# A change to a kernel

A Trainium2 kernel in raw Bass. Each change is traced through the code before it is run; then its result is given, and at the end why.

## The inputs

The reference program's inputs, by name, type and shape:

~~~text
x: float32 [3327, 64]
adj: float32 [3327, 3327]
L0_gnn_W: float32 [128, 64]
L0_gnn_b: float32 [64]
L1_gnn_t: float32 [1]
L1_gnn_B: float32 [64, 64]
L1_gnn_W1: float32 [65, 128]
L1_gnn_b1: float32 [128]
L1_gnn_W2: float32 [128, 64]
L1_gnn_b2: float32 [64]
L2_gnn_weight: float32 [64, 64]
L2_gnn_bias: float32 [64]
L3_gnn_weight: float32 [64, 64]
L3_gnn_bias: float32 [64]
~~~

## The kernel

This version passes the check below. Parts that the changes do not touch are left out, as marked.

~~~python
import concourse.bass as bass
from concourse import mybir
from contextlib import ExitStack
N = 3327
D = 64
HID = 128
P = 128
NB = 26
NP = NB * P
NC = NB // 2
CW = 2 * P
TURNS = 7
KN = 6
NW = D + 1
SPL = 3 * D
EXB = 38
UB = (8, 6)
UO = (0, 8)
UT = (2, 8)
HORIZON = 100
EDGE = 16384.0
MIN_NORM = 1e-15
LN_FLOOR = 2.0 ** -63
TANH_CLIP = 1.0 - 168 * 2.0 ** -24
EPS = 1e-05
L2_EPS = 1e-12
NORM_FLOOR = 2.0 ** -22
def gnn_stack(nc, x, adj_cols, adj_mask, w_self, w_neigh, b0, t1, bt1, w11, b11, w12, b12,
              w_hyp, b_hyp, w_dec, b_dec, out):
    fp32, bf16, i16 = mybir.dt.float32, mybir.dt.bfloat16, mybir.dt.int16
    ALU, ACT = mybir.AluOpType, mybir.ActivationFunctionType
    AX = mybir.AxisListType.X
    ctx = ExitStack()
    with ctx:
        cursor = [(nc.sbuf_base + 63) // 64 * 64]
        def place(name, shape, dt=fp32):
            n = 1
            for s in shape[1:]:
                n *= s
            at = cursor[0]
            cursor[0] = at + (n * mybir.dt.size(dt) + 31) // 32 * 32
            return nc.alloc_sbuf_tensor_at(name, shape, dt, offset=at)
        def sem(name):
            return ctx.enter_context(nc.semaphore(name))
        ident = place("ident", [P, P])
        counts = place("counts", [P, NB, NB], bf16)
        deg = place("deg", [P, NB])
        base = place("base", [P, NB, D])
# ... lines 49 to 84 left out
        zero_row = place("zero_row", [1, 512], bf16)
        ident16 = place("ident16", [P, P], bf16)
        order = place("order", [P, P], bf16)
        row_quad = place("row_quad", [P, 2, 4, D])
# ... lines 89 to 97 left out
        UW = [n * P for n in UB]
# ... lines 99 to 113 left out
        behind3 = cursor[0]
        adj4 = [place("adj4_0", [P, NB * CW], bf16)]
        assert cursor[0] <= nc.sbuf_usable_end, cursor
        cursor[0] = late
        adj4.append(place("adj4_1", [P, NB * CW], bf16))
        w_exp = [place(f"w_exp{k}", [P, NB, CW], i16) for k in range(2)]
        o_buf = place("o_buf", [P, 2, 2, D])
# ... lines 121 to 125 left out
        lo = ctx.enter_context(nc.psum_tensor("lo", [P, 2048], fp32))
        hi = ctx.enter_context(nc.psum_tensor("hi", [P, 2048], fp32))
        agg = lo[:, :].rearrange("p (b n) -> p b n", b=4)
        tp = hi[:, 0:512]
        mm = hi[:, 512:1024]
        ux = hi[:, 1024:1536].rearrange("p (b n) -> p b n", b=2)
        one = hi[:, 1536:2048]
        ux_bank = hi[:, 1024:1536]
        side_ps = [b.rearrange("p (b k n) -> p b k n", b=2, k=2) for b in (tp, mm)]
        dist_ps = hi[:, 0:1024]
        turn_ps = hi[:, 1024:2048].rearrange("p (k n) -> p k n", k=2)
        exp_ps = [hi[:, 0:1024], hi[:, 1024:2048]]
        def acc_at(j):
            return j * 72 + j // 7 * 8
# ... lines 140 to 183 left out
        dist_ready = sem("dist_ready")
        apart = sem("apart")
        prod_ready = sem("prod_ready")
        inv_ready = sem("inv_ready")
# ... lines 188 to 207 left out
        tanh3_ready = sem("tanh3_ready")
        adj4_loaded = [sem(f"adj4_loaded{k}") for k in range(2)]
        exps_made = [sem(f"exps_made{k}") for k in range(2)]
        exps_read = [sem(f"exps_read{k}") for k in range(2)]
# ... lines 212 to 215 left out
            def __init__(self, eng, s):
                self.eng, self.s, self.n, self.base = eng, s, 0, 0
            def __call__(self, ins):
                ins.then_inc(self.s, 1)
                self.n += 1
                self.eng.wait_ge(self.s, self.base + self.n)
            def go(self, ins):
                ins.then_inc(self.s, 1)
                self.n += 1
            def turn(self, start, index, steps):
                self.base, self.n = start + index * steps, 0
        def each_pair(eng, body):
            body(0, 0)
            body(1, 1)
            with eng.Fori(2, NC - 1, 2) as c:
                body(c, 0)
                body(c + 1, 1)
            body(NC - 1, 0)
        UNITS = 4 * NC
        QUADS = [(j, min(4, NB - j)) for j in range(0, NB, 4)]
        NQ = len(QUADS)
        NORMS_AT = NC - NQ
        GROUP = [(j, min(4, NB - j)) for j in range(0, NB, 4)]
        GROUPS = ((len(GROUP) + 1) // 2, len(GROUP) // 2)
        W_SHIFT = 128.0 * HORIZON - EDGE
        def wide(v, n=D):
            return v.unsqueeze(2).broadcast_to([P, v.shape[1], n])
        def pair(t, c):
            return t[:, bass.ds(2 * c, 2)]
# ... lines 245 to 266 left out
            def load_mask(i, r, u, s):
                if not isinstance(s, int) or s >= 1:
                    sp.wait_ge(tr_ready, 2 * (4 * s + 2 * r + u) - 6)
                    sp.wait_ge(dir_ready[u], 2 * s + r - 1)
                at = u * (UW[0] + 6 * P)
                sp.dma_start(mask[u][r][:, :], adj_mask[i, :, at:at + UW[u] + 6 * P]) \
                    .then_inc(mask_loaded[u][r], 16)
# ... lines 274 to 280 left out
            def send(c, q):
                sp.wait_ge(out_made, c + 1)
                sp.dma_start(pair(out, c), o_buf[:, q]).then_inc(out_sent[q], 16)
# ... lines 284 to 287 left out
        def _(pool):
            def load_adj(c, q):
                pool.dma_start(adj[:, c], adj_cols[c]).then_inc(adj_loaded[q], 16)
# ... lines 291 to 300 left out
            def next_adj(c, q):
                pool.wait_ge(adj_loaded[q], (c // 2) * 16)
                load_adj(c, q)
# ... lines 304 to 310 left out
            def residual(c):
                pool.wait_ge(ux_copied, c + 1)
                xb, u, parts, x2 = ux_in[:, :, 0:D], ux_in[:, :, D:2 * D], pair(xb_spl, c), pair(base, c)
                step.go(pool.tensor_copy(parts[:, :, 0:D], xb))
                step(pool.tensor_tensor(x2, xb, wide(deg[:, bass.ds(2 * c, 2)]), ALU.mult))
                step.go(pool.tensor_tensor(xb, xb, parts[:, :, 0:D], ALU.subtract))
                step(pool.tensor_tensor(x2, x_in[:, c % 3], x2, ALU.subtract))
                step(pool.tensor_copy(parts[:, :, D:2 * D], xb))
                step(pool.tensor_tensor(parts[:, :, 2 * D:SPL], xb, parts[:, :, D:2 * D], ALU.subtract))
                pool.tensor_tensor(x2, x2, u, ALU.add).then_inc(base_ready, 1)
            for c in range(NC):
                residual(c)
            pool.wait_ge(agg_ready, NC)
            step(pool.memset(ident16[:, :], 0.0))
            pool.affine_select(out=ident16[:, :], in_=ident16[:, :], compare_op=ALU.not_equal, fill=1.0,
                               base=0, pattern=[[-1, P]], channel_multiplier=1).then_inc(late_made, 1)
            step(pool.memset(order[:, :], 0.0))
# ... lines 328 to 336 left out
            def split_rows(c):
                pool.wait_ge(h2_ready, c + 1)
                v, rest, got = pair(h2, c), rows[:, :, 0:D], pair(parts, c)
                part = [got[:, :, k * D:(k + 1) * D] for k in range(TURNS)]
                step(pool.tensor_copy(part[5], v))
                step(pool.tensor_tensor(rest, v, part[5], ALU.subtract))
                step(pool.tensor_copy(part[6], rest))
                pool.tensor_tensor(part[4], rest, part[6], ALU.subtract).then_inc(parts_ready, 1)
                pool.wait_ge(parts_ready, c + 1)
# ... lines 346 to 351 left out
            def norm(t, k):
                if not isinstance(t, int) or t >= 2:
                    pool.wait_ge(atanh_ready, t - 1)
                pool.wait_ge(inv_ready, t + 1)
                pool.tensor_tensor(nrm[k % 2][:, :], dist[k % 2][:, :], gain[k][:, :], ALU.mult).then_inc(nrm_ready, 1)
            def twice_atanh(t, k):
                u = k % 2
                pool.wait_ge(logs_ready, t + 1)
                pool.tensor_tensor(atanh[u][:, :], atanh[u][:, :], nrm[u][:, :], ALU.subtract) \
                    .then_inc(atanh_ready, 1)
            def masked(s, r):
                t = 4 * s + 2 * r
                pool.wait_ge(gain_ready, t + 1)
                pool.wait_ge(mask_loaded[0][r], 16 * s + 16)
                if not isinstance(t, int) or t >= 2:
                    pool.wait_ge(dir_used, t - 1)
                pool.tensor_tensor(p_dir[0][:, :], gain[2 * r][:, :], mask[0][r][:, 0:UW[0]], ALU.mult) \
                    .then_inc(dir_ready[0], 1)
            def units(s):
                for k in range(4):
                    t = 4 * s + k
                    if not isinstance(t, int) or t >= 1:
                        norm(t - 1, (k - 1) % 4)
                    if not isinstance(t, int) or t >= 2:
                        twice_atanh(t - 2, (k - 2) % 4)
                    if k == 1 and (not isinstance(s, int) or s >= 1):
                        masked(s - 1, 1)
                    elif k == 3:
                        masked(s, 0)
            def load_adj4(c, q):
                pool.dma_start(adj4[q][:, :], adj_cols[c]).then_inc(adj4_loaded[q], 16)
            load_adj4(0, 0)
            units(0)
            with pool.Fori(1, NC) as s:
                units(s)
            norm(UNITS - 1, 3)
            twice_atanh(UNITS - 2, 2)
            masked(NC - 1, 1)
            twice_atanh(UNITS - 1, 3)
            pool.wait_ge(tr_used, UNITS)
            load_adj4(1, 1)
            step(pool.memset(later[:, :, :], 0.0))
# ... lines 394 to 399 left out
            def next_adj4(c, q):
                pool.wait_ge(exps_made[0], GROUPS[0] * (c - 1))
                pool.wait_ge(exps_made[1], GROUPS[1] * (c - 1))
                load_adj4(c, q)
# ... lines 404 to 408 left out
        def _(act):
            step = Chain(act, act_step)
            def root(n, dst, src):
                act.wait_ge(var_ready, n + 1)
                act.activation(dst, src, ACT.Sqrt).then_inc(root_ready, 1)
            def deviation(n, dst, src):
                act.wait_ge(var_ready, n + 1)
                act.activation(dst, src, ACT.Sqrt, scale=1.0 / D, bias=EPS).then_inc(root_ready, 1)
# ... lines 417 to 419 left out
            def copy_hT(c):
                act.wait_ge(turned, NQ + c + 1)
                act.activation(hT[0:D, :], tp[0:D, 0:CW], ACT.Copy).then_inc(hT_ready, 1)
            for i, (j, n) in enumerate(QUADS):
                act.wait_ge(turned, i + 1)
                if i >= 2:
                    act.wait_ge(z_ready, i - 1)
                act.activation(hT4[0:D, i % 2, 0:n * P], (tp, ux_bank)[i % 2][0:D, 0:n * P], ACT.Copy) \
                    .then_inc(hT_ready, 1)
            for k in range(NC + 1):
# ... lines 430 to 444 left out
            AHEAD = NC - 4
            def copy_parts(c):
                act.wait_ge(parts_ready, c + 1)
                got = pair(parts, c)
                for to, part in ((2, 5), (0, 6)):
                    ins = act.activation(got[:, :, to * D:(to + 2) * D].rearrange("p b (k d) -> p b k d", k=2),
                                         got[:, :, part * D:(part + 1) * D].unsqueeze(2)
                                         .broadcast_to([P, 2, 2, D]), ACT.Copy)
                ins.then_inc(parts_copied, 1)
# ... lines 454 to 457 left out
            def copy_own(c):
                act.wait_ge(parts_turned, c + 1)
                act.activation(pair(own, c).rearrange("p b k n -> p b (k n)"),
                               agg[:, c % 2 * 2:c % 2 * 2 + 2, 0:3 * P], ACT.Copy, scale=-2.0).then_inc(own_copied, 1)
            def copy_far_n(k):
                j, n = QUADS[k]
                act.wait_ge(norms_turned, k + 1)
                act.activation(far_n[:, j * P:(j + n) * P], ux_bank[0:KN, 0:n * P], ACT.Copy) \
                    .then_inc(far_n_copied, 1)
# ... lines 467 to 479 left out
            def inverse(t, k):
                act.wait_ge(prod_ready, t + 1)
                step(act.activation(gain[k][:, :], gain[k][:, :], ACT.Ln, bias=LN_FLOOR))
                act.activation(gain[k][:, :], gain[k][:, :], ACT.Exp, scale=-0.5).then_inc(inv_ready, 1)
            def logs(t, k):
                u = k % 2
                act.wait_ge(nrm_ready, t + 1)
                step(act.activation(nrm[u][:, :], nrm[u][:, :], ACT.Relu, scale=-1.0, bias=TANH_CLIP))
                if not isinstance(t, int) or t >= 2:
                    act.wait_ge(gain_ready, t - 1)
                act.activation(atanh[u][:, :], nrm[u][:, :], ACT.Ln, scale=-1.0, bias=1.0 + TANH_CLIP)
                act.activation(nrm[u][:, :], nrm[u][:, :], ACT.Ln, bias=1.0 - TANH_CLIP).then_inc(logs_ready, 1)
            def units(s):
                for r in range(2):
                    for u in range(2):
                        k = 2 * r + u
                        t = 4 * s + k
                        step.turn(act3, t, 2)
                        if isinstance(t, int) and t == 0:
                            step.n = 1
                        inverse(t, k)
                        if not isinstance(t, int) or t >= 1:
                            logs(t - 1, (k - 1) % 4)
            act3 = step.n - 1
            units(0)
            with act.Fori(1, NC) as s:
                units(s)
            step.turn(act3, UNITS, 2)
            step.n = 0
            logs(UNITS - 1, 3)
            def copy_feat(i):
                w = QUADS[i % NQ][1] * P
                act.wait_ge(quad_turned, i + 1)
                if i >= 2:
                    act.wait_ge(lin_ready, i - 1)
                act.activation(featT[:, i % 2, 0:w], (tp, ux_bank)[i % 2][0:D, 0:w], ACT.Copy) \
                    .then_inc(feat_ready, 1)
            for k, (j, n) in enumerate(QUADS):
                act.wait_ge(counts_turned, k + 1)
                act.activation(countsT[:, j * P:(j + n) * P], agg[0:NB, k % 2, 0:n * P], ACT.Copy) \
                    .then_inc(counts_copied, 1)
            for i in range(NQ):
                copy_feat(i)
            root(3 * NC + 1, pn[:, 6, :], pn[:, 5, :])
            act.wait_ge(nv_ready, 1)
            act.activation(pn[:, 7, :], pn[:, 6, :], ACT.Tanh).then_inc(tanh3_ready, 1)
            def group_weights(c, q, g):
                (j, n), k = GROUP[g], g % 2
                act.wait_ge(exps_made[k], GROUPS[k] * c + g // 2 + 1)
                if g == 0 and (not isinstance(c, int) or c >= 2):
                    act.wait_ge(agg_ready, 2 * NC + c - 1)
                act.activation(w_exp[q][:, j:j + n, :].rearrange("p j n -> p (j n)"),
                               exp_ps[k][:, 0:n * CW], ACT.Relu, bias=W_SHIFT).then_inc(exps_read[k], 1)
            for g in range(len(GROUP)):
                group_weights(0, 0, g)
            deviation(3 * NC + 2, pn[:, 2, :], pn[:, 3, :])
            for i in range(NQ, 2 * NQ):
                copy_feat(i)
            def weights(c, q):
                for g in range(0, len(GROUP), 2):
                    group_weights(c, q, g)
            weights(1, 1)
            with act.Fori(2, NC - 1, 2) as c:
                weights(c, 0)
                weights(c + 1, 1)
            weights(NC - 1, 0)
        @block.tensor
        def _(pe):
            pe.wait_ge(weights_loaded, 160)
            pe.wait_ge(consts_made, 2)
            pe.wait_ge(rows_made, 5)
            pe.matmul(one[:, 0:1], t_rows, t_one[:, :], start=True, stop=True).then_inc(bias_ps_ready, 1)
            def turn_pair(c):
                pe.wait_ge(h_ready, NQ + c + 1)
                pe.wait_ge(hT_ready, NQ + c)
                for b in range(2):
                    ins = pe.matmul(tp[0:D, b * P:(b + 1) * P], t_c[:, b, :], ident[:, :], start=True, stop=True)
                ins.then_inc(turned, 1)
            def turn_first(i):
                pe.wait_ge(h_ready, i + 1)
                if i >= 2:
                    pe.wait_ge(hT_ready, i - 1)
                for m in range(QUADS[i][1]):
                    ins = pe.transpose((tp, ux_bank)[i % 2][0:D, m * P:(m + 1) * P], h_quad[:, i % 2, m, :],
                                       ident[:, :])
                ins.then_inc(turned, 1)
            pe.wait_ge(bias_ready, 1)
            turn_first(0)
            for i in range(NQ):
                if i + 1 < NQ:
                    turn_first(i + 1)
                pe.wait_ge(hT_ready, i + 1)
                if i >= 2:
                    pe.wait_ge(z_split, i - 1)
                for m in range(QUADS[i][1]):
                    ins = pe.matmul((mm, one)[i % 2][:, m * P:(m + 1) * P], hT4[:, i % 2, m * P:(m + 1) * P],
                                    w0[:, :], start=True, stop=True)
                ins.then_inc(z_ready, 1)
            def gather(c, b, n, terms, width, first=0, last=NB):
                if b == 0 and first == 0 and n >= 2:
                    pe.wait_ge(agg_read, n - 1)
                for j in range(first, last):
                    ins = pe.matmul(agg[:, n % 2 * 2 + b, 0:width],
                                    adj[:, c, j * CW + b * P:j * CW + (b + 1) * P],
                                    terms[:, j, 0:width], start=(j == 0), stop=(j == NB - 1))
                if b == 1 and last == NB:
                    ins.then_inc(agg_ready, 1)
            EARLY = NC - 3
            pe.wait_ge(z_split, NQ)
            for k in range(NC + 2):
                c = k - 2
                if c >= 0:
                    turn_pair(c)
                if k < NC:
                    pe.wait_ge(adj_loaded[k % 2], (k // 2 + 1) * 16)
                    gather(k, 0, k, z_spl, SPL + NB)
                else:
                    pe.wait_ge(base_ready, EARLY)
                    gather(k - NC, 0, k, xb_spl, SPL, 0, 2 * EARLY)
                if c >= 0:
                    pe.wait_ge(hT_ready, NQ + c + 1)
                    if c >= 1:
                        pe.wait_ge(ux_copied, c)
                        pe.wait_ge(tanh_ready, c)
                    pe.matmul(mm[:, 0:CW], w1h[:, :], hT[0:D, :], start=True, stop=True).then_inc(hid_ready, 1)
                    for b in range(2):
                        pe.matmul(ux[:, b, 0:2 * D], hT[:, b * P:(b + 1) * P], w1u[:, :], start=b == 0, stop=False,
                                  skip_group_check=True)
                if k < NC:
                    gather(k, 1, k, z_spl, SPL + NB)
                else:
                    gather(k - NC, 1, k, xb_spl, SPL, 0, 2 * EARLY)
                if c >= 0:
                    pe.wait_ge(tanh_ready, c + 1)
                    for b in range(2):
                        ins = pe.matmul(ux[:, b, D:2 * D], hidT[:, b * P:(b + 1) * P], w1o[:, :],
                                        start=False, stop=b == 1, skip_group_check=True)
                    ins.then_inc(ux_ready, 1)
            pe.wait_ge(base_ready, NC)
            for c in range(NC):
                for b in range(2):
                    gather(c, b, NC + c, xb_spl, SPL, 2 * EARLY if c < 2 else 0)
            pe.wait_ge(late_made, 3)
            pe.wait_ge(agg_read, 2 * NC)
            def distances(s, r, u):
                t = 4 * s + 2 * r + u
                if t >= 1:
                    pe.wait_ge(apart, t)
                i = 2 * s + r
                for k, (w, v) in enumerate(((own[:, i, 0, :], far12), (own[:, i, 1, :], far12),
                                            (own[:, i, 2, :], far31), (own_n[:, i * P:(i + 1) * P], far_n))):
                    for at in range(0, UW[u], 512):
                        n = min(512, UW[u] - at)
                        col = s * CW + UO[u] * P + at
                        ins = pe.matmul(dist_ps[:, at:at + n], w, v[:, col:col + n], start=k == 0, stop=k == 3)
                ins.then_inc(dist_ready, 1)
            def turn_norms(k):
                j, n = QUADS[k]
                pe.wait_ge(norms_ready, 1)
                if k >= 1:
                    pe.wait_ge(far_n_copied, k)
                    pe.wait_ge(own_n_copied, k)
                for first, bank in ((0, ux_bank), (3, one)):
                    for m in range(n):
                        ins = pe.matmul(bank[0:KN, m * P:(m + 1) * P], norms[:, j + m, first:first + KN],
                                        ident16[:, :], start=True, stop=True)
                ins.then_inc(norms_turned, 1)
            for c in range(NC):
                pe.wait_ge(parts_ready, c + 1)
                pe.wait_ge(parts_copied, c + 1)
                if c >= 2:
                    pe.wait_ge(own_copied, c - 1)
                    pe.wait_ge(far_copied, c - 1)
                for b in range(2):
                    i = 2 * c + b
                    for k, first in enumerate((0, 2, 3)):
                        pe.matmul(agg[:, c % 2 * 2 + b, k * P:(k + 1) * P],
                                  parts[:, i, first * D:first * D + P], ident16[:, :], start=True, stop=True)
                    for k, first in enumerate((5, 4)):
                        ins = pe.matmul(side_ps[c % 2][:, b, k, :], parts[:, i, first * D:first * D + P],
                                        ident16[:, :], start=True, stop=True)
                ins.then_inc(parts_turned, 1)
                if c >= NORMS_AT:
                    turn_norms(c - NORMS_AT)
            pe.wait_ge(own_copied, NC)
            pe.wait_ge(far_copied, NC)
            pe.wait_ge(far_n_copied, NQ)
            pe.wait_ge(own_n_copied, NQ)
            distances(0, 0, 0)
            for k, (j, n) in enumerate(QUADS):
                pe.wait_ge(far_n_copied, k + 1)
                if k >= 4:
                    pe.wait_ge(row_copied[k % 2], (k - 4) // 2 + 1)
                pe.matmul(agg[:, k % 4, 0:n * P], pick_b[:, :], far_n[:, j * P:(j + n) * P],
                          start=True, stop=True).then_inc(row_ready, 1)
            pe.wait_ge(row_copied[0], (NQ + 1) // 2)
            pe.wait_ge(row_copied[1], NQ // 2)
            for b in range(4):
                pe.matmul(agg[:, b, :], zero_row[:, 0:P], zero_row[:, :], start=True, stop=False,
                          skip_group_check=True)
            def turn_gains(s, r, u):
                t = 4 * s + 2 * r + u
                pe.wait_ge(gain_ready, t + 1)
                for h in range(2):
                    if t >= 1:
                        pe.wait_ge(tr_ready, 2 * t - 1 + h)
                    for k in range(3):
                        at = (UT[u] - UO[u] + 3 * h + k) * P
                        ins = pe.transpose(turn_ps[:, h, k * P:(k + 1) * P], gain[2 * r + u][:, at:at + P],
                                           ident[:, :])
                    ins.then_inc(turn_ready, 1)
            def sums(s, r, u):
                pe.wait_ge(dir_ready[u], 2 * s + r + 1)
                for k in range(UB[u]):
                    at = acc_at((2 * s + UO[u] + k) % NB)
                    ins = pe.matmul(lo[:, at:at + NW], p_dir[u][:, k * P:(k + 1) * P],
                                    xrow[:, 2 * s + r, :], start=False, stop=False, skip_group_check=True)
                ins.then_inc(dir_used, 1)
            def sums_turned(s, r, u):
                at = acc_at(2 * s + r)
                for h in range(2):
                    pe.wait_ge(tr_ready, 2 * (4 * s + 2 * r + u) + 1 + h)
                    for k in range(3):
                        m = 3 * h + k
                        ins = pe.matmul(lo[:, at:at + NW], p_tr[u][:, m * P:(m + 1) * P],
                                        xrow[:, 2 * s + UT[u] + m, :], start=False, stop=False,
                                        skip_group_check=True)
                ins.then_inc(tr_used, 1)
            order_of = [(s, r, u) for s in range(NC) for r in range(2) for u in range(2)]
            for t in range(UNITS + 4):
                if t == 3:
                    pe.wait_ge(wrapped, 5)
                if t + 1 < UNITS:
                    distances(*order_of[t + 1])
                if t >= 4:
                    sums(*order_of[t - 4])
                    sums_turned(*order_of[t - 4])
                if 3 <= t < UNITS + 3:
                    turn_gains(*order_of[t - 3])
            pe.wait_ge(late_loaded, 64)
            pe.wait_ge(sums_read, 1)
            for k, (j, n) in enumerate(QUADS):
                if k >= 2:
                    pe.wait_ge(counts_copied, k - 1)
                for m in range(n):
                    ins = pe.matmul(agg[0:NB, k % 2, m * P:(m + 1) * P], counts[:, j + m, :],
                                    ident16[:, :], start=True, stop=True)
                ins.then_inc(counts_turned, 1)
            def turn_quad(i):
                pe.wait_ge(quad_ready, i + 1)
                if i >= 2:
                    pe.wait_ge(feat_ready, i - 1)
                for m in range(QUADS[i % NQ][1]):
                    ins = pe.transpose((tp, ux_bank)[i % 2][0:D, m * P:(m + 1) * P], row_quad[:, i % 2, m, :],
                                       ident[:, :])
                ins.then_inc(quad_turned, 1)
            def linear(i, w):
                pe.wait_ge(feat_ready, i + 1)
                if i >= 2:
                    pe.wait_ge(lin_read, i - 1)
                for m in range(QUADS[i % NQ][1]):
                    ins = pe.matmul((mm, one)[i % 2][:, m * D:(m + 1) * D], featT[:, i % 2, m * P:(m + 1) * P],
                                    w[:, :], start=True, stop=True)
                ins.then_inc(lin_ready, 1)
            def exponents(c, g):
                (j, n), k = GROUP[g], g % 2
                if g >= 2 or c >= 1:
                    pe.wait_ge(exps_read[k], GROUPS[k] * c + g // 2)
                for m in range(n):
                    dst = exp_ps[k][:, m * CW:(m + 1) * CW]
                    pe.matmul(dst, order[:, :], adj4[c % 2][:, (j + m) * CW:(j + m + 1) * CW],
                              start=True, stop=False)
                    ins = pe.matmul(dst, later[:, j + m, :], countsT[:, c * CW:(c + 1) * CW],
                                    start=False, stop=True)
                ins.then_inc(exps_made[k], 1)
            for first, w in ((0, w2h), (NQ, w3d)):
                turn_quad(first)
                for i in range(first, first + NQ):
                    if i + 1 < first + NQ:
                        turn_quad(i + 1)
                    linear(i, w)
                if first == 0:
                    pe.wait_ge(lin_read, NQ)
                    pe.wait_ge(counts_copied, NQ)
                    pe.wait_ge(late_made, 4)
                    pe.wait_ge(adj4_loaded[0], 16)
                    for g in range(len(GROUP)):
                        exponents(0, g)
                    for k in range(2):
                        pe.wait_ge(exps_read[k], GROUPS[k])
            pe.wait_ge(lin_read, 2 * NQ)
            def decayed(c, g):
                todo = [(b, j) for b in range(2) for j in range(NB)]
                first, last = (len(todo) * x // len(GROUP) for x in (g, g + 1))
                if g == 0:
                    for k in range(2):
                        pe.wait_ge(exps_read[k], GROUPS[k] * (c + 1))
                    if c >= 2:
                        pe.wait_ge(agg_read, 2 * NC + c - 1)
                for b, j in todo[first:last]:
                    ins = pe.matmul(agg[:, c % 2 * 2 + b, 0:SPL],
                                    w_exp[c % 2][:, j, b * P:(b + 1) * P].bitcast(bf16),
                                    s_spl[:, j, :], start=(j == 0), stop=(j == NB - 1))
                if g == len(GROUP) - 1:
                    ins.then_inc(agg_ready, 1)
            for c in range(1, NC + 1):
                if c < NC:
                    pe.wait_ge(adj4_loaded[c % 2], (c // 2 + 1) * 16)
                for g in range(len(GROUP)):
                    if c < NC:
                        exponents(c, g)
                    decayed(c - 1, g)
        @block.vector
        def _(dve):
            step = Chain(dve, dve_step)
            s = [small[:, k, :] for k in range(16)]
            def root(n):
                dve.wait_ge(root_ready, n + 1)
            dve.memset(hT[D:NW, :], 1.0).then_inc(rows_made, 1)
            dve.memset(hT4[D:NW, :, :], 1.0).then_inc(rows_made, 1)
            dve.memset(w0[D:NW, D:2 * D], 0.0).then_inc(rows_made, 1)
            dve.memset(w1u[0:D, D:2 * D], 0.0).then_inc(rows_made, 1)
            dve.memset(w1u[D:NW, 0:D], 0.0).then_inc(rows_made, 1)
            dve.wait_ge(x_all_loaded, 16)
            sa = [st_all[:, k, :] for k in range(4)]
            step(dve.tensor_reduce(sa[0], x_all[:, :, :], AX, ALU.add))
            step(dve.scalar_tensor_tensor(x_all[:, :, :], wide(sa[0]), -1.0 / D, x_all[:, :, :], ALU.mult, ALU.add))
            step(dve.tensor_tensor(sq_all[:, :, :], x_all[:, :, :], x_all[:, :, :], ALU.mult))
            dve.tensor_reduce(sa[1], sq_all[:, :, :], AX, ALU.add).then_inc(var_ready, 1)
            root(0)
            step(dve.reciprocal(sa[3], sa[2]))
            def norm0(i):
                j, n = QUADS[i]
                if i >= 2:
                    dve.wait_ge(turned, i - 1)
                dve.scalar_tensor_tensor(h_quad[:, i % 2, 0:n], x_all[:, j:j + n], 0.0, wide(sa[3][:, j:j + n]),
                                         ALU.max, ALU.mult).then_inc(h_ready, 1)
            def split(chain, dst, v, rest, last):
                chain(dve.tensor_copy(dst[:, :, 0:D], v))
                chain(dve.tensor_tensor(rest, v, dst[:, :, 0:D], ALU.subtract))
                chain(dve.tensor_copy(dst[:, :, D:2 * D], rest))
                dve.tensor_tensor(dst[:, :, 2 * D:SPL], rest, dst[:, :, D:2 * D], ALU.subtract).then_inc(last, 1)
            norm0(0)
            norm0(1)
            for i, (j, n) in enumerate(QUADS):
                if i + 2 < NQ:
                    norm0(i + 2)
                dve.wait_ge(z_ready, i + 1)
                m = (mm, one)[i % 2][:, 0:n * P].rearrange("p (b n) -> p b n", b=n)
                step.go(dve.tensor_copy(base[:, j:j + n], m[:, :, 0:D]))
                split(step, z_spl[:, j:j + n, 0:SPL], m[:, :, D:2 * D], r_quad[:, 0:n], z_split)
            def layer_norm(v, h, n, event):
                step(dve.tensor_reduce(s[7], v, AX, ALU.add))
                step(dve.scalar_tensor_tensor(t_b[:, :, :], wide(s[7]), -1.0 / D, v, ALU.mult, ALU.add))
                step(dve.tensor_tensor(t_c[:, :, :], t_b[:, :, :], t_b[:, :, :], ALU.mult))
                dve.tensor_reduce(s[8], t_c[:, :, :], AX, ALU.add).then_inc(var_ready, 1)
                root(n)
                step(dve.reciprocal(s[10], s[9]))
                dve.scalar_tensor_tensor(h, t_b[:, :, :], 0.0, wide(s[10]), ALU.max, ALU.mult) \
                    .then_inc(event, 1)
            def sum_parts(v):
                return v.rearrange("p b (k d) -> p b d k", k=3)
            def layer12(c, q):
                step.turn(start1, c, STEPS1)
                dve.wait_ge(agg_ready, c + 1)
                got = agg[:, 2 * q:2 * q + 2, :]
                step.go(dve.tensor_tensor(rows[:, :, :], got[:, :, 0:SPL], pair(z_spl, c)[:, :, 0:SPL], ALU.add))
                step.go(dve.tensor_copy(pair(counts, c), got[:, :, SPL:SPL + NB]))
                dve.tensor_reduce(deg[:, bass.ds(2 * c, 2)], got[:, :, SPL:SPL + NB], AX, ALU.add) \
                    .then_inc(agg_read, 1)
                dve.wait_ge(agg_read, c + 1)
                step.go(dve.tensor_scalar(s[1], deg[:, bass.ds(2 * c, 2)], 1.0, 1.0, ALU.add, ALU.max))
                step(dve.tensor_reduce(t_a[:, :, :], sum_parts(rows[:, :, :]), AX, ALU.add))
                step(dve.reciprocal(s[2], s[1]))
                step(dve.tensor_tensor(t_a[:, :, :], t_a[:, :, :], wide(s[2]), ALU.mult))
                step(dve.tensor_tensor(t_a[:, :, :], t_a[:, :, :], pair(base, c), ALU.add))
                step(dve.scalar_tensor_tensor(t_b[:, :, :], t_a[:, :, :], 0.0, t_a[:, :, :], ALU.max, ALU.mult))
                dve.tensor_reduce(s[3], t_b[:, :, :], AX, ALU.add).then_inc(var_ready, 1)
                root(2 * c + 1)
                step(dve.tensor_scalar(s[5], s[4], L2_EPS, None, ALU.max))
                step(dve.reciprocal(s[6], s[5]))
                step(dve.scalar_tensor_tensor(t_b[:, :, :], t_a[:, :, :], 0.0, wide(s[6]), ALU.max, ALU.mult))
                dve.wait_ge(x_in_sem[c % 3], (c // 3 + 1) * 16)
                step(dve.tensor_tensor(x_in[:, c % 3], t_b[:, :, :], x_in[:, c % 3], ALU.add))
                if not isinstance(c, int) or c >= 1:
                    dve.wait_ge(turned, NQ + c)
                layer_norm(x_in[:, c % 3], t_c[:, :, :], 2 * c + 2, h_ready)
                assert step.n == STEPS1, step.n
            start1 = step.n
            for c in range(NC):
                layer12(c, c % 2)
            def layer2(c, q):
                step.turn(start2, c, STEPS2)
                dve.wait_ge(agg_ready, NC + c + 1)
                dve.tensor_reduce(t_a[:, :, :], sum_parts(agg[:, 2 * q:2 * q + 2, 0:SPL]), AX, ALU.add) \
                    .then_inc(agg_read, 1)
                dve.wait_ge(agg_read, NC + c + 1)
                step(dve.tensor_tensor(t_a[:, :, :], t_a[:, :, :], pair(base, c), ALU.add))
                dve.tensor_scalar(pair(base, c), t_a[:, :, :], 0.0, None, ALU.add).then_inc(x2_ready, 1)
                layer_norm(t_a[:, :, :], pair(h2, c), 2 * NC + 1 + c, h2_ready)
                dve.wait_ge(h2_ready, c + 1)
                step(dve.tensor_tensor(t_b[:, :, :], pair(h2, c), pair(h2, c), ALU.mult))
                step(dve.tensor_reduce(x2[:, 2 * c:2 * c + 2], t_b[:, :, :], AX, ALU.add))
                assert step.n == STEPS2, step.n
            start2 = start1 + STEPS1 * NC
            for c in range(NC):
                layer2(c, 1 - c % 2)
            start3 = start2 + STEPS2 * NC
            step.turn(start3, 0, 0)
            dve.wait_ge(h2_ready, NC)
            step(dve.memset(zero_row[:, :], 0.0))
            step(dve.memset(norms[:, :, 3:6], 1.0))
            n2 = x2[:, :].unsqueeze(2)
            rest, rest3 = pn[:, 0, :], pn[:, 0, :].unsqueeze(2)
            step(dve.tensor_copy(norms[:, :, 0:1], n2))
            step.go(dve.tensor_copy(norms[:, :, 6:7], n2))
            step(dve.tensor_tensor(rest3, n2, norms[:, :, 0:1], ALU.subtract))
            step.go(dve.tensor_copy(norms[:, :, 1:2], rest3))
            step(dve.tensor_copy(norms[:, :, 7:8], rest3))
            step(dve.tensor_tensor(norms[:, :, 2:3], rest3, norms[:, :, 1:2], ALU.subtract))
            dve.tensor_copy(norms[:, :, 8:9], norms[:, :, 2:3]).then_inc(norms_ready, 1)
            step(dve.tensor_scalar(x_b[:, :], x2[:, :], -1.0, 1.0, ALU.mult, ALU.add))
            for c in range(NC):
                dve.wait_ge(parts_turned, c + 1)
                got = side_ps[c % 2]
                for k, far in ((0, far12), (1, far31)):
                    ins = dve.tensor_copy(far[:, c * CW:(c + 1) * CW].rearrange("p (b n) -> p b n", b=2),
                                          got[:, :, k, :])
                    step.go(ins) if k == 0 else ins.then_inc(far_copied, 1)
                if c >= NORMS_AT:
                    j, n = QUADS[c - NORMS_AT]
                    dve.wait_ge(norms_turned, c - NORMS_AT + 1)
                    dve.tensor_copy(own_n[:, j * P:(j + n) * P], one[0:KN, 0:n * P]).then_inc(own_n_copied, 1)
            for k in range(1, NQ, 2):
                j, n = QUADS[k]
                dve.wait_ge(row_ready, k + 1)
                dve.tensor_copy(x_b_row[:, j * P:(j + n) * P], agg[:, k % 4, 0:n * P]).then_inc(row_copied[1], 1)
            dve.wait_ge(far_copied, NC)
            for far in (far12, far31):
                dve.tensor_copy(far[:, NP:EXB * P], far[:, 0:EXB * P - NP]).then_inc(wrapped, 1)
            dve.wait_ge(xrow_ready, 2)
            step.go(dve.tensor_scalar(xrow[:, 0:NB, D:NW], n2, 1.0, None, ALU.add))
            dve.tensor_scalar(xrow[:, NB:EXB, D:NW], x2[:, 0:EXB - NB].unsqueeze(2), 1.0, None, ALU.add) \
                .then_inc(wrapped, 1)
            dve.wait_ge(far_n_copied, NQ)
            dve.tensor_copy(far_n[:, NP:EXB * P], far_n[:, 0:EXB * P - NP]).then_inc(wrapped, 1)
            dve.wait_ge(row_copied[0], (NQ + 1) // 2)
            dve.wait_ge(row_copied[1], NQ // 2)
            dve.tensor_copy(x_b_row[:, NP:EXB * P], x_b_row[:, 0:EXB * P - NP]).then_inc(wrapped, 1)
            dve.wait_ge(wrapped, 5)
            start3 += step.n
            step.turn(start3, 0, 0)
            def front(s, r, u):
                t = 4 * s + 2 * r + u
                if not isinstance(t, int) or t >= 1:
                    dve.wait_ge(prod_ready, t)
                dve.wait_ge(dist_ready, t + 1)
                d, w = den[:, 0:UW[u]], dist_ps[:, 0:UW[u]]
                step(dve.scalar_tensor_tensor(d, x_b_row[:, bass.ds(s * CW + UO[u] * P, UW[u])],
                                              x_b[:, bass.ds(2 * s + r, 1)], w, ALU.mult, ALU.add))
                if not isinstance(t, int) or t >= 2:
                    dve.wait_ge(nrm_ready, t - 1)
                dve.scalar_tensor_tensor(dist[u][:, :], d, NORM_FLOOR, w, ALU.mult, ALU.max) \
                    .then_inc(apart, 1)
            def product(s, r, u):
                t = 4 * s + 2 * r + u
                dve.wait_ge(apart, t + 1)
                if not isinstance(t, int) or t >= 4:
                    dve.wait_ge(tr_ready, 2 * t - 6)
                    dve.wait_ge(dir_ready[u], 2 * s + r - 1)
                dve.scalar_tensor_tensor(gain[2 * r + u][:, :], den[:, 0:UW[u]], MIN_NORM, dist[u][:, :],
                                         ALU.max, ALU.mult).then_inc(prod_ready, 1)
            def back(s, r, u):
                t = 4 * s + 2 * r + u
                dve.wait_ge(atanh_ready, t + 1)
                dve.scalar_tensor_tensor(gain[2 * r + u][:, :], atanh[u][:, :], 0.5, gain[2 * r + u][:, :],
                                         ALU.mult, ALU.mult).then_inc(gain_ready, 1)
                dve.wait_ge(gain_ready, t + 1)
                dve.wait_ge(mask_loaded[u][r], 16 * s + 16)
                if u == 1:
                    if not isinstance(t, int) or t >= 2:
                        dve.wait_ge(dir_used, t - 1)
                    dve.tensor_tensor(p_dir[u][:, :], gain[2 * r + u][:, :], mask[u][r][:, 0:UW[u]], ALU.mult) \
                        .then_inc(dir_ready[u], 1)
            def back_turned(s, r, u):
                t = 4 * s + 2 * r + u
                if not isinstance(t, int) or t >= 2:
                    dve.wait_ge(tr_used, t - 1)
                for h in range(2):
                    dve.wait_ge(turn_ready, 2 * t + h + 1)
                    dve.tensor_tensor(p_tr[u][:, 3 * h * P:3 * (h + 1) * P], turn_ps[:, h, 0:3 * P],
                                      mask[u][r][:, UW[u] + 3 * h * P:UW[u] + 3 * (h + 1) * P], ALU.mult) \
                        .then_inc(tr_ready, 1)
            def units(s):
                for k in range(4):
                    step.turn(start3, 4 * s + k, 1)
                    front(s, k // 2, k % 2)
                    if not isinstance(s, int) or s >= 1:
                        back_turned(s - 1, k // 2, k % 2)
                    product(s, k // 2, k % 2)
                    if k == 3:
                        back(s, 0, 0)
                    elif not isinstance(s, int) or s >= 1:
                        back(s - 1, (k + 1) // 2, (k + 1) % 2)
# ... lines 984 to 986 left out
            with dve.Fori(2, NC) as s:
                units(s)
            start3 += UNITS
            step.turn(start3, 0, 0)
            back_turned(NC - 1, 0, 0)
# ... lines 992 to 998 left out
            step(dve.tensor_tensor(p[3], p[3], p[4], ALU.mult))
            dve.wait_ge(tr_used, UNITS)
            u_sum, tmp, lin = post[0], post[1], post[2]
            for b in range(4):
# ... lines 1003 to 1011 left out
            def rows_out(i, v, scale, op0):
                j, n = QUADS[i % NQ]
                if i >= 2:
                    dve.wait_ge(quad_turned, i - 1)
                dve.scalar_tensor_tensor(row_quad[:, i % 2, 0:n], v[:, j:j + n], 0.0 if op0 == ALU.max else 1.0,
                                         wide(scale[:, j:j + n]), op0, ALU.mult).then_inc(quad_ready, 1)
            def product(i):
                dve.wait_ge(lin_ready, i + 1)
                n = QUADS[i % NQ][1]
                return (mm, one)[i % 2][:, 0:n * D].rearrange("p (b n) -> p b n", b=n)
            def take(i):
                j, n = QUADS[i]
                dve.tensor_tensor(lin[:, j:j + n], product(i), b2_all[:, :].unsqueeze(1).broadcast_to([P, n, D]),
                                  ALU.add).then_inc(lin_read, 1)
                dve.wait_ge(lin_read, i + 1)
                step(dve.tensor_tensor(tmp[:, j:j + n], lin[:, j:j + n], lin[:, j:j + n], ALU.mult))
                ins = dve.tensor_reduce(p[5][:, j:j + n], tmp[:, j:j + n], AX, ALU.add)
                step.go(ins) if i < NQ - 1 else ins.then_inc(var_ready, 1)
            def ahead(first, out_of, into):
                out_of(first)
                out_of(first + 1)
                for i in range(first, first + NQ):
                    if i + 2 < first + NQ:
                        out_of(i + 2)
                    into(i)
            dve.wait_ge(late_loaded, 64)
            def agg_out(i):
                j, n = QUADS[i]
                step(dve.tensor_tensor(t_quad[:, 0:n], h2[:, j:j + n], wide(p[2][:, j:j + n]), ALU.mult))
                step(dve.tensor_tensor(u_sum[:, j:j + n], u_sum[:, j:j + n], t_quad[:, 0:n], ALU.subtract))
                rows_out(i, u_sum, p[3], ALU.mult)
# ... lines 1043 to 1059 left out
            def split4(i):
                j, n = QUADS[i % NQ]
                split(step, s_spl[:, j:j + n], product(i), t_quad[:, 0:n], lin_read)
            ahead(NQ, lambda i: rows_out(i, hc, p[3], ALU.max), split4)
            start4 = start3 + step.n
            def layer4(c, q):
                for g, (j, n) in enumerate(GROUP):
                    if g % 2 == 1:
                        dve.wait_ge(exps_made[1], GROUPS[1] * c + g // 2 + 1)
                        if g == 1 and (not isinstance(c, int) or c >= 2):
                            dve.wait_ge(agg_ready, 2 * NC + c - 1)
                        dve.tensor_scalar(w_exp[q][:, j:j + n, :].rearrange("p j n -> p (j n)"),
                                          exp_ps[1][:, 0:n * CW], W_SHIFT, 0.0, ALU.add, ALU.max) \
                            .then_inc(exps_read[1], 1)
            def result(c, q):
                step.turn(start4, c, 1)
                dve.wait_ge(agg_ready, 2 * NC + c + 1)
                dve.tensor_reduce(t_a[:, :, :], sum_parts(agg[:, 2 * q:2 * q + 2, 0:SPL]), AX, ALU.add) \
                    .then_inc(agg_read, 1)
                dve.wait_ge(agg_read, 2 * NC + c + 1)
                if not isinstance(c, int) or c >= 2:
                    dve.wait_ge(out_sent[q], c // 2 * 16)
                step(dve.tensor_scalar(t_a[:, :, :], t_a[:, :, :], 2.0 ** (127 - HORIZON), None, ALU.mult))
                dve.tensor_tensor(o_buf[:, q], t_a[:, :, :], pair(base, c), ALU.add).then_inc(out_made, 1)
                dve.wait_ge(out_made, c + 1)
            def both(c, q):
                layer4(c, q)
                if not isinstance(c, int) or c >= 2:
                    result(c - 2, q)
# ... lines 1089 to 1099 left out
def kernel(x, adj, L0_gnn_W, L0_gnn_b, L1_gnn_t, L1_gnn_B, L1_gnn_W1, L1_gnn_b1, L1_gnn_W2, L1_gnn_b2,
# ... lines 1101 to 1133 left out
    for name, a in laid.items():
        arrays[f"in_{name}"] = np.ascontiguousarray(a)
        args.append(nc.dram_tensor(f"in_{name}", a.shape, mybir.dt.from_np(a.dtype), kind="ExternalInput").ap())
    args.append(nc.dram_tensor("out_rows", (P, NB, D), mybir.dt.float32, kind="ExternalOutput").ap())
# ... lines 1138 to 1141 left out
~~~

## The check

Each version is built for the chip and then run in the instruction-level simulator with its race detector on. The run must end, and the outputs must be finite and agree with the reference within bounds. A version can fail by a data race, a semaphore race, a deadlock, NaN or inf, wrong values, a read of memory that it has not written, or a refusal by the build. The simulator fills memory that was never written with NaN and refuses most reads of bytes that still belong to an earlier tile.

## Change 1, to the kernel above

~~~diff
--- before.py
+++ after.py
@@ -705,10 +705,17 @@
                                         xrow[:, 2 * s + UT[u] + m, :], start=False, stop=False,
                                         skip_group_check=True)
                 ins.then_inc(tr_used, 1)
+            def hold_clock(n):
+                for _ in range(n):
+                    pe.matmul(tp[:, :], ident16[:, :], adj4[0][:, 0:512], start=True, stop=True)
             order_of = [(s, r, u) for s in range(NC) for r in range(2) for u in range(2)]
             for t in range(UNITS + 4):
                 if t == 3:
                     pe.wait_ge(wrapped, 5)
+                if t == UNITS:
+                    pe.wait_ge(apart, UNITS)
+                    pe.wait_ge(adj4_loaded[0], 16)
+                    hold_clock(0)
                 if t + 1 < UNITS:
                     distances(*order_of[t + 1])
                 if t >= 4:
@@ -716,6 +723,7 @@
                     sums_turned(*order_of[t - 4])
                 if 3 <= t < UNITS + 3:
                     turn_gains(*order_of[t - 3])
+            hold_clock(12)
             pe.wait_ge(late_loaded, 64)
             pe.wait_ge(sums_read, 1)
             for k, (j, n) in enumerate(QUADS):
@@ -767,6 +775,7 @@
                         exponents(0, g)
                     for k in range(2):
                         pe.wait_ge(exps_read[k], GROUPS[k])
+                    hold_clock(12)
             pe.wait_ge(lin_read, 2 * NQ)
             def decayed(c, g):
                 todo = [(b, j) for b in range(2) for j in range(NB)]
~~~

### Trace

1. Hunks in order.
   - Hunk 1a defines `hold_clock(n)`: n matmuls into `tp` (hi columns 0:512, one 2 KiB bank), stationary `ident16`, moving `adj4[0][:, 0:512]`, with no semaphore increment.
   - Hunk 1b adds, at t == UNITS (52), waits `apart >= 52` and `adj4_loaded[0] >= 16`, then `hold_clock(0)`.
   - Hunk 2 adds `hold_clock(12)` after the unit loop.
   - Hunk 3 adds `hold_clock(12)` in the `first == 0` branch, after both `exps_read` waits.

2. Operand legality. Both operands are bf16 with 128 partitions; `ident16` is [128,128] and the moving slice has 512 columns out of NB*CW = 6656. The output is 512 fp32, exactly one bank, with `start=True, stop=True`. `ident16` is complete by `pe.wait_ge(late_made, 3)`, which precedes all of this. These are legal.

3. Can the t = 52 waits deadlock? `apart` reaches 52 through `front` of unit 51, and `distances` of unit 51 was issued at t = 50. In Vector order, unit 51's front follows `back_turned` of unit 46 and `back` of unit 47. The former needs `turn_ready` 94, from `turn_gains` of unit 46 at t = 49, and `tr_used` 45, from t = 48. The latter needs `dir_used` 46, from `sums` of unit 45 at t = 49. Front itself needs `nrm_ready` 50, and Pool's `norm` of unit 49 comes after `masked(11, 1)`, which needs `dir_used` 45. All of these PE steps come before t = 52, so the wait is met.

4. `adj4_loaded[0] >= 16`: Pool calls `load_adj4(0, 0)` before `units(0)`, so the 16 arrives independently of PE. `hold_clock(0)` runs an empty loop. Closed.

5. Hunk 2, PSUM side. `tp` is the first half of `dist_ps`. Its last reader is unit 51's front: the second `scalar_tensor_tensor` raises `apart` to 52, and the first read is chained through `step`. PE has already waited for 52. `back_turned` may still be reading `turn_ps`, but that is hi 1024:2048, other banks. The open accumulations are in `lo`, outside the zero region of `tp`. The next `tp` writer is `turn_quad`, on the same engine, and the Trainium skill's TensorE page says MATMULs complete in program order.

6. Hunk 2, SBUF side. Could something rewrite `adj4[0]` here? The only printed later loads are `load_adj4(1, 1)`, into the other buffer, and those in `next_adj4`, which need `exps_made` counts of at least GROUPS times (c - 1). For c = 2 that is 4 and 3, and no exponents have been issued yet. Closed for this site.

7. Hunk 3, PSUM side. `exponents(0, g)` filled `exp_ps[0]`, which contains `tp`; ACT reads it and increments `exps_read[0]`. GROUP has 7 entries, so GROUPS = (4, 3), and PE has waited for 4 and 3. `copy_feat` reads of `tp` for i < NQ precede `feat_ready`, which `linear` waits on. The `tp` write is clean.

8. Hunk 3, SBUF side. Who may write `adj4[0]` now? `next_adj4(c, q)` waits only for
   `pool.wait_ge(exps_made[0], GROUPS[0] * (c - 1))` and the same on `exps_made[1]`, then DMAs into `adj4[q]`. For c = 2, q = 0 the thresholds are 4 and 3. They are met when the last matmuls of `exponents(0, 6)` and `exponents(0, 5)` complete, which is when chunk 0's legitimate reading of `adj4[0]` ends.

9. Does anything hold that DMA until `hold_clock(12)` has read? The twelve matmuls come after the last `exps_made` increment and carry no increment of their own. PE additionally waits for `exps_read` before them, so the DMA is released even earlier relative to them. Pool is at or near that point: `late_made` 4, which PE waits on before `exponents(0, 0)`, is Pool-side setup in part left out. The call of `next_adj4` is also left out, but its body and the PE wait `adj4_loaded[c % 2], (c // 2 + 1) * 16` at c = 2 show that chunk 2 goes into `adj4[0]`. The DMA writes all 6656 columns, 0:512 included.

10. Consequence of the overlap: the matmul products are overwritten by `turn_quad` and never read, so values stay right and finite. The access conflict itself stays: a DMA write against a PE read of the same SBUF bytes with no ordering semaphore.

11. Weighing: the waits and PSUM writes close, and hunk 2 closes. Hunk 3 reads `adj4[0]` after the semaphore that frees it for the chunk 2 load. The forecast is a report from the race detector on `adj4_0`.

Verdict before the run: it fails with a data race (chance of passing: 5 in 100).

### Result

The version failed with a data race.

~~~text
RaceCondition: Single-core race (core 0)
READ(adj4_0_120) without proper synchronization with prior op WRITE(adj4_0_120) that updates adj4_loaded0 to 32, but this READ only waited on adj4_loaded0 >= 16. The prior op is SDMA packets on SWDGE queue 0 (qPoolDynamic) engines 0,1,2,3,4,5,6,7,8,9,10,11,12,13,14,15 (#15 on engine 0).
Prior Instruction I-757 :  PL DMACopy out=[dt.bfloat16@adj4_0_120_set:[[6656, 128], [1, 6656]], R64[Pool_bcreg0_lo:Pool_bcreg0_hi]] in=[dt.float32@in_adj_cols_set:R[Pool_tmp_755][[6656, 128], [1, 6656]], R64[Pool_bcreg0_lo:Pool_bcreg0_hi]] queue=qPoolDynamic mode=Copy oob_is_err=True cce_op=AluOpType.bypass single_packet=False ant_dge_precooked=False  update:S[adj4_loaded0]+=16
Current Instruction I-5188 :  PE Matmult wait:S[exps_read1]>=3 out=[dt.float32@hi_set:[[2048, 128], [1, 512]]] in=[dt.bfloat16@adj4_0_120_set:[[6656, 128], [1, 512]], dt.bfloat16@ident16_85_set:[[128, 128], [1, 128]]] start_tensor_calc=True stop_tensor_calc=True tile_size=(128, 128) tile_position=(0, 0) 
~~~

## Trying a fix

Steps 8 and 9 found this fault. Pool's I-757 is the chunk 2 load that raises `adj4_loaded0` to 32; PE's I-5188, after `exps_read1` >= 3, is hunk 3's first read of `adj4[0]`. That call needs loaded columns whose release comes later: `adj4[1]`.

~~~diff
--- before.py
+++ after.py
@@ -706,7 +706,7 @@
                                         skip_group_check=True)
                 ins.then_inc(tr_used, 1)
-            def hold_clock(n):
+            def hold_clock(n, q=0):
                 for _ in range(n):
-                    pe.matmul(tp[:, :], ident16[:, :], adj4[0][:, 0:512], start=True, stop=True)
+                    pe.matmul(tp[:, :], ident16[:, :], adj4[q][:, 0:512], start=True, stop=True)
             order_of = [(s, r, u) for s in range(NC) for r in range(2) for u in range(2)]
             for t in range(UNITS + 4):
@@ -776,5 +776,6 @@
                     for k in range(2):
                         pe.wait_ge(exps_read[k], GROUPS[k])
-                    hold_clock(12)
+                    pe.wait_ge(adj4_loaded[1], 16)
+                    hold_clock(12, 1)
             pe.wait_ge(lin_read, 2 * NQ)
             def decayed(c, g):
~~~

Chunk 1 is in `adj4[1]` once its semaphore reaches 16. The chunk 3 load needs `exps_made` 8 and 6, which only `exponents(1, g)` supplies, later on PE than the twelve reads. Pool issues `load_adj4(1, 1)` right after `tr_used` 52, so the new wait cannot deadlock on printed lines. Hunk 2 still reads `adj4[0]` before any release. The remaining risk is a second conflict, in `tp` or left-out code, and it looks small. Chance of passing: 93 in 100.

The patched version passed the check.

The run confirms that with chunk 1's columns as operand no conflict is reported; the patched version was not run on a chip. The patch cures the fault. The new `adj4_loaded[1]` wait is needed by the new operand, and it gives up the second `hold_clock(12)` starting before chunk 1 has loaded. That the chunk 3 load goes through `next_adj4` rests on its call, which is left out. The passing run shows no second conflict in the simulator.

## Why change 1 failed

The rule is in the code: the last `exps_made` increment of a chunk is what frees its `adj4` buffer, so a later read of that buffer has no protection until PE waits for the buffer's next load. Before the change, the last chunk 0 read of `adj4[0]` was a matmul of `exponents(0, g)`, which lies no later than that increment.

On a chip (not run) the harm would likely be nil: `hold_clock` products in `tp` are overwritten before any reader, and the read does not alter the DMA's data. The overview page still calls unsynchronised access a hazard.

The trace in hindsight. The forecast was right, and by the real cause. Steps 8 and 9 decided it. One clause of step 5 is false, though harmless: `back_turned` cannot still be reading `turn_ps` at the first `hold_clock(12)`, because `sums_turned` of unit 51, in the last turn of the unit loop, has already waited for `tr_ready` 103 and 104, which the last `back_turned` raises. Step 10 names only `turn_quad` as overwriting the products, but `turn_quad` writes only partitions 0 to 63 of `tp`; partitions 64 to 127 are overwritten by a later `exponents`, also before any reader, so the conclusion of the step stands. The call of `next_adj4` lies in left-out lines; step 9 inferred chunk 2's buffer from the PE wait, and the message settles it with `adj4_loaded0` going to 32. The patched version keeps the `apart` wait and both `hold_clock(12)` calls, so steps 3 and 7 and the conclusion of step 5 stand in the simulator. It also keeps `adj4[0]` as the operand of the first call, so step 6 stands there too.

To carry over. When filler work is added that reads a double-buffered tile, find the semaphore that frees that buffer for its next load and check that the new read comes before that increment, or that it waits for the next load to complete and comes before the increment that frees the buffer again. This holds even if the result of the read is thrown away.
